# Token block with convolution mixing, feed-forward layers and sixteen-head softmax attention

A Trainium2 kernel in raw Bass, and a series of changes to it. Each change is traced through the code, then its result is given.

Each engine runs its own program, and counting semaphores order the engines against one another and against the DMAs. After the convolution mixer and the first feed-forward layer, queries and keys are split into two parts in `qk_s`, stored to `q_scr` and `k_scr` in DRAM, and loaded per quad of four heads into the three-slot rings `qt` and `kt`. For each of eight quads PE walks 16 steps: it writes score blocks as numbered items into PSUM banks 0, 1 and 3, ACT exponentiates them into the four-slot ring `pexp`, and PE accumulates them with `v4` into `bank(2)`. Before and during this, PE computes 256 units of scores into `pm[0]` and `pm[1]`, which DVE reduces to maxima, and Pool splits these for the softmax shift of each half. `exp_mm` and `exp_done` count items written and read, `m_mm` and `m_read` count units, `pv_mm` counts finished accumulation steps, and `o_copied` counts halves that ACT has moved out of `bank(2)`.

## The inputs

The reference program's inputs, by name, type and shape:

~~~text
L0_attn_a_x: float32 [2, 1024, 128]
L0_attn_a_norm_w: float32 [128]
L0_attn_a_in_w: float32 [512, 128]
L0_attn_a_in_b: float32 [512]
L0_attn_a_dwa_k: float32 [256, 1, 4]
L0_attn_a_dwa_b: float32 [256]
L0_attn_a_A: float32 [256, 16]
L0_attn_a_Bm: float32 [16, 256]
L0_attn_a_sym_k: float32 [256, 1, 9]
L0_attn_a_sym_b: float32 [256]
L0_attn_a_pw_w: float32 [256, 256]
L0_attn_a_pw_b: float32 [256]
L0_attn_a_ha_w: float32 [128, 256]
L0_attn_a_ha_b: float32 [128]
L0_attn_a_hb_w: float32 [128, 256]
L0_attn_a_hb_b: float32 [128]
L0_attn_a_fuse_w: float32 [256, 256]
L0_attn_a_fuse_b: float32 [256]
L0_attn_a_out_w: float32 [128, 256]
L0_attn_a_out_b: float32 [128]
L0_attn_b_qkv_w: float32 [384, 128]
L0_attn_b_qkv_b: float32 [384]
L0_attn_b_out_w: float32 [128, 128]
L0_attn_b_out_b: float32 [128]
L0_ffn_fast_b: float32 [16, 16]
L0_ffn_w_fc: float32 [512, 128]
L0_ffn_w_proj: float32 [128, 512]
L0_ffn_u: float32 [512, 16]
L0_ffn_v: float32 [16, 128]
L0_ffn_gate: float32 []
~~~

## The kernel

This version passes the check below. Parts that the changes do not touch are left out, as marked.

~~~python
from contextlib import ExitStack
import concourse.bass as bass
from concourse import mybir
F32 = mybir.dt.float32
F32R = mybir.dt.float32r
ALU = mybir.AluOpType
ACT = mybir.ActivationFunctionType
AX = mybir.AxisListType
P = 128
B, L, D = 2, 1024, 128
NT = B * L // P
BT = L // P
CH = 512
NCH = B * L // CH
TC = CH // P
DI = 2 * D
KC = DI // P
DS = 16
DC = 4
KS = 9
PAD = 4
LP = L + 2 * PAD
HID = 512
KH = HID // P
RANK = 16
H, HD = 16, 8
QH = 4
GQ = H // QH
NQ = B * GQ
PARTS = 2
PAIRS = QH // 2
TILE = P // 2
QK_ROWS = PARTS * PARTS * HD
ROWS = TILE
SHIFT_ROW = ROWS - PARTS
NBUF = 3
VW = 32
EPS_LN, EPS_RMS = 1e-5, 1e-6
SCALE = float(HD) ** -0.5
STEPS = 2 * BT
NR = 3
NPB = 4
ORDER = "ememaememb"
EBANKS = (0, 1, 3)
MRING = 2
COPY_O_AT = (1, 1)
MS = ORDER.count("m") // 2
HT = QH * TC
NU = HT
LEAD = 8
UNITS = 2 * NQ * NU
TURN_MAX_AT = (5, 2)
TURN_O_AT = 2
STORED = 16 * 2 * PARTS
EXP_HEADS = (2, 3, 0, 1)
PROJECT_AT = (11, 12)
SHIFT = 16 * 2 * PARTS
assert MS * BT == NU and LEAD % MS == 0
assert STEPS % NPB == 0
IN_B, SYM_B, DWA_B, PW_B, HA_B, HB_B, FU_B, NORM = 0, 4, 6, 8, 10, 11, 12, 14
NVEC = 15
BQK = DI + DS
# ... lines 63 to 65 left out
WIDE_IN = 0
IN_ORDER = [(0, 2), (0, 3), (1, 2), (1, 3), (0, 0), (0, 1), (1, 0), (1, 1)]
WIDE_Y = WIDE_IN + 4 * NCH
WIDE_F1 = WIDE_Y + KC * NCH
WIDE_QK = WIDE_F1 + KH * NCH
WIDE_F2 = WIDE_QK + 2 * NCH
def exp_item(n, s, j):
    half, tile = divmod(s, BT)
    maxima = min(2 * NQ, 1 + 2 * n + half + ((tile, j) >= TURN_MAX_AT))
    outputs = max(0, 2 * n - 1 + half + (tile >= TURN_O_AT))
    return (n * STEPS + s) * QH + j + maxima + outputs
def max_item(hn):
    if hn == 0:
        return 0
    n, half = divmod(hn - 1, 2)
    return exp_item(n, half * BT + TURN_MAX_AT[0], TURN_MAX_AT[1]) - 1
def out_item(hn):
    n, half = divmod(hn + 1, 2)
    return exp_item(n, half * BT + TURN_O_AT, 0) - 1
def build(nc, ins, out):
    x_d, norm_w, in_w, in_b, dwa_k, dwa_b, A_d, Bm_d, sym_k, sym_b, pw_w, pw_b, ha_w, ha_b, hb_w, hb_b, \
        fuse_w, fuse_b, out_w, out_b, qkv_w, qkv_b, ao_w, ao_b, fb_d, wfc_d, wproj_d, u_d, v_d, gate_d = ins
    ctx = ExitStack()
    with ctx:
        def sb(name, shape, dt=F32):
            return ctx.enter_context(nc.sbuf_tensor(name, shape, dt))
        def sem(name):
            return ctx.enter_context(nc.semaphore(name))
# ... lines 94 to 169 left out
        qk_s = [attn_f[:, 0:2 * PARTS * CH], gate_f[:, NR * CH:NR * CH + 2 * PARTS * CH]]
        qk_s = [b.rearrange("p (w i c) -> p w i c", w=2, i=PARTS) for b in qk_s]
        u_rows = h[:, :, :].rearrange("p i d -> p (i d)").rearrange("p (b l) -> p b l", b=B)
        tap_bufs = [attn_f[:, i * CH:(i + 1) * CH] for i in range(4)]
        mx = sb("mx", [P, 2, HT])
        mx_s = sb("mx_s", [P, 2, PARTS * HT])
        nm_s = sb("nm_s", [PARTS * HT, P])
        ps = [ctx.enter_context(nc.psum_tensor(f"ps{i}", [P, CH], F32)) for i in range(4)]
        pm = [ctx.enter_context(nc.psum_tensor(f"pm{i}", [P, 2 * CH], F32)) for i in range(MRING)]
        def bank(i):
            return ps[i][:, :] if i < 4 else pm[(i - 4) // 2][:, (i % 2) * CH:(i % 2 + 1) * CH]
        def e_bank(item):
            return bank(EBANKS[item % len(EBANKS)])
        def tap_buf(j):
            return tap_bufs[(j - 1) % 4]
        q_scr = nc.dram_tensor("q_scr", [PARTS, B, GQ * 2 * HD, 2, PAIRS, CH], F32, kind="Internal").ap()
        k_scr = nc.dram_tensor("k_scr", [PARTS, B, GQ * 2 * HD, 2, PAIRS, CH], F32, kind="Internal").ap()
        s_x = [sem(f"s_x{c}") for c in range(NCH)]
        s_w_in, s_w_taps, s_w_mix, s_vec = sem("s_w_in"), sem("s_w_taps"), sem("s_w_mix"), sem("s_vec")
# ... lines 189 to 202 left out
        part0_ready = sem("part0_ready")
        scr_done = [sem(f"scr_done{i}") for i in range(2)]
        qk_in = [sem(f"qk_in{r}") for r in range(NBUF)]
        shift_in, v4_ready = sem("shift_in"), sem("v4_ready")
        exp_mm, exp_done, pv_mm = sem("exp_mm"), sem("exp_done"), sem("pv_mm")
        o_copied = sem("o_copied")
        m_mm, m_read = sem("m_mm"), sem("m_read")
        shift_split, o_turned = sem("shift_split"), sem("o_turned")
        attn_flat = sem("attn_flat")
        ao_biased, stored = sem("ao_biased"), sem("stored")
        x_src = x_d.rearrange("b (i p) d -> p (b i) d", p=P)
        out_dst = out.rearrange("b (i p) d -> p (b i) d", p=P)
        vectors = [(at, v.rearrange("(m p) -> m p", p=P)) for at, v in (
            (IN_B, in_b), (SYM_B, sym_b), (DWA_B, dwa_b), (PW_B, pw_b), (HA_B, ha_b), (HB_B, hb_b), (FU_B, fuse_b),
            (NORM, norm_w))]
        q_k_biases = [(w, i, qkv_b.rearrange("(a x i w d) -> w i a x d", a=1, w=3, d=HD, i=PAIRS)[w, i])
                      for w in range(2) for i in range(PAIRS)]
        block = ctx.enter_context(nc.Block())
        @block.sync
        def _(sp):
            for c in range(NCH):
                sp.dma_start(x[:, TC * c:TC * c + TC, :], x_src[:, TC * c:TC * c + TC, :]).then_inc(s_x[c], 16)
            for at, v in vectors[5:]:
                sp.dma_start(vec_n[at:at + v.shape[0], :], v).then_inc(s_vec, 16)
            for dst, src in ((ksym[:, :, :], sym_k.rearrange("(k p) o t -> p k (o t)", p=P)),
                             (a_n[:, :, :], A_d.rearrange("(k p) s -> p k s", p=P)),
                             (kdwa[:, :, :], dwa_k.rearrange("(k p) o t -> p k (o t)", p=P))):
                sp.dma_start(dst, src).then_inc(s_w_taps, 16)
            sp.dma_start(wfc_n[:, :, :], wfc_d.rearrange("(m p) d -> p m d", p=P)).then_inc(s_w_tern, 16)
            sp.dma_start(wpr_n[:, :], wproj_d).then_inc(s_w_tern, 16)
            for dst, src in ((pw_n[:, :, :], pw_w.rearrange("(k p) c -> p k c", p=P)), (hb_n[:, :], hb_w),
                             (ha_n[:, :], ha_w), (fu_n[:, :, :], fuse_w.rearrange("(k p) c -> p k c", p=P)),
                             (ow_n[:, :], out_w), (bm_n[:, :], Bm_d)):
                sp.dma_start(dst, src).then_inc(s_w_mix, 16)
            for w, i, v in q_k_biases:
                dst = bqk_n[w:w + 1, :].rearrange("a (x d i) -> a i x d", d=HD, i=PAIRS)
                sp.dma_start(dst[:, i, :, :], v, allow_slow_non_contiguous=True).then_inc(s_w_mix, 16)
            sp.dma_start(u_n[:, :, :], u_d.rearrange("(m p) r -> p m r", p=P)).then_inc(s_w_ffn, 16)
            sp.dma_start(v_n[:, :], v_d).then_inc(s_w_ffn, 16)
            sp.dma_start(fb_n[:, :], fb_d).then_inc(s_w_ffn, 16)
            sp.dma_start(gate_n[:, :], gate_d.broadcast_to([RANK, 1])).then_inc(s_w_ffn, 16)
            sp.wait_ge(pads_ready, 5)
            for b in range(B):
                sp.wait_ge(u_read, 2 * (b + 1))
                for t in range(DC):
                    at = PAD + 1 - t
                    sp.dma_start(us[32 * t:32 * t + 32, b, at:at + L],
                                 u_rows[32 * t:32 * t + 32, b, :]).then_inc(us_in[b], 16)
            def store_parts(c):
                b, half = divmod(c, 2)
                for w, scr in ((0, q_scr), (1, k_scr)):
                    sp.wait_ge(wide_read, WIDE_QK + 2 * c + w + 1)
                    for i in range(PARTS):
                        dst = scr[i, b, :, half, :, :]
                        sp.dma_start(dst, qk_s[c % 2][:, w, i, :]).then_inc(scr_done[c % 2], 16)
            def load_quad(n):
                b, g = divmod(n, GQ)
                for hh in range(2):
                    rows = slice((2 * g + hh) * HD, (2 * g + hh + 1) * HD)
                    for i in range(PARTS):
                        at = TILE * hh + i * PARTS * HD
                        src = q_scr[i, b, rows, :, :, :].rearrange("d h j t -> d (h j t)")
                        dst = qt[n % NBUF][at:at + PARTS * HD, :, :, :].bitcast(F32).rearrange("x h j t -> x (h j t)")
                        sp.dma_start(dst, src.unsqueeze(1).broadcast_to([HD, PARTS, PAIRS * L])).then_inc(
                            qk_in[n % NBUF], 16)
                        src = k_scr[:, b, rows, :, :, :].rearrange("r d h j t -> d r (h j t)")
                        dst = kt[n % NBUF][at:at + PARTS * HD, :, :, :].bitcast(F32).rearrange("x h j t -> x (h j t)")
                        sp.dma_start(dst, src).then_inc(qk_in[n % NBUF], 16)
            def load_shift(hn):
                sp.wait_ge(exp_done, max_item(hn) + 1)
                n, half = divmod(hn, 2)
                for hh in range(2):
                    for i in range(PARTS):
                        at = TILE * hh + SHIFT_ROW + i
                        dst = qt[n % NBUF][at:at + 1, half, :, :].bitcast(F32)
                        sp.dma_start(dst.rearrange("a j (c p) -> a (j c) p", p=P),
                                     nm_s[(hh * PARTS + i) * BT:(hh * PARTS + i + 1) * BT, :]).then_inc(shift_in, 16)
            sp.wait_ge(consts_ready, 4 * NBUF)
            store_parts(0)
            store_parts(1)
            for i in range(2):
                sp.wait_ge(scr_done[i], STORED)
            load_quad(0)
            store_parts(2)
            store_parts(3)
            load_quad(1)
            load_shift(0)
            for n in range(NQ):
                if 1 <= n and n + 2 < NQ:
                    sp.wait_ge(exp_mm, exp_item(n - 1, STEPS - 1, QH - 1) + 1)
                    if n + 2 == GQ:
                        for i in range(2):
                            sp.wait_ge(scr_done[i], 2 * STORED)
                    load_quad(n + 2)
                load_shift(2 * n + 1)
# ... lines 298 to 301 left out
            for c in range(NCH):
                sp.wait_ge(tok_read, TOK_F2[c] + 1)
                sp.dma_start(out_dst[:, TC * c:TC * c + TC, :], x[:, TC * c:TC * c + TC, :]).then_inc(stored, 16)
            sp.wait_ge(stored, 16 * NCH)
        @block.gpsimd
        def _(pool):
# ... lines 308 to 311 left out
            for w in range(2):
                for i in range(PAIRS):
                    src = qkv_w.rearrange("(x i w d) e -> w i x d e", w=3, d=HD, i=PAIRS)[w, i]
                    pool.dma_start(qkv_n[i:P:PAIRS, w, :], src).then_inc(s_w_att, 16)
            src = qkv_w.rearrange("(h w d) e -> w h d e", w=3, d=HD)[2]
            pool.dma_start(qkv_n[:, 2, :], src).then_inc(s_w_att, 16)
            pool.dma_start(ao_n[:, :], ao_w).then_inc(s_w_att, 16)
            pool.dma_start(aob_bc[:, :], ao_b.rearrange("(a d) -> a d", a=1).broadcast_to([P, D])).then_inc(s_w_att, 16)
            pool.dma_start(ob_bc[:, :], out_b.rearrange("(a d) -> a d", a=1).broadcast_to([P, D])).then_inc(s_w_att, 16)
            src = qkv_b.rearrange("(a h w d) -> w a h d", a=1, w=3, d=HD)[2].broadcast_to([P, H, HD])
            pool.dma_start(bv_bc[:, :].rearrange("p (h d) -> p h d", d=HD), src).then_inc(s_w_att, 16)
            edges = val[:, :, :, :].rearrange("p b k l -> p (b k) l")
            pool.memset(edges[:, :, 0:PAD], 0.0).then_inc(pads_ready, 1)
# ... lines 325 to 329 left out
            for i in range(NT):
                pool.tensor_scalar(xr[:, i, :], x[:, i, :], xr_c[:, i:i + 1], small[:, 0, 6, i:i + 1],
                                   ALU.mult, ALU.add).then_inc(xr_step, 1)
            pool.wait_ge(s_w_att, 16 * 9)
            for i in range(NT):
                pool.wait_ge(xr_step, i + 1)
                pool.tensor_tensor(xr[:, i, :], xr[:, i, :], ob_bc[:, :], ALU.add).then_inc(xr_ready, 1)
            for j in range(1, KS):
# ... lines 338 to 340 left out
                dst = acc[:, B - 1, KC - 1, CH:L]
                pool.tensor_tensor(dst, dst, tap_buf(j), ALU.add).then_inc(tap_added, 1)
            pool.wait_ge(tap_added, KS - 1)
            for r in range(NBUF):
                for hh in range(2):
                    rows = slice(TILE * hh + QK_ROWS, TILE * hh + ROWS)
                    pool.memset(qt[r][rows, :, :, :].bitcast(F32), 0.0).then_inc(consts_ready, 1)
                    pool.memset(kt[r][rows, :, :, :].bitcast(F32), -1.0).then_inc(consts_ready, 1)
            pool.wait_ge(consts_ready, 4 * NBUF)
            pool.wait_ge(tok_read, TOK_MIX[-1] + 1)
            for r in range(NBUF):
                pool.memset(v4[r][:, :, :, :], 0.0).then_inc(v4_zero, 1)
            pool.wait_ge(v4_zero, NBUF)
            for r in range(NBUF):
                pool.memset(v4[r][:, :, :, HD:HD + 1], 1.0).then_inc(v4_ones, 1)
# ... lines 356 to 362 left out
            def quad_v(n):
                b, g = divmod(n, GQ)
                if n >= NBUF:
                    pool.wait_ge(pv_mm, STEPS * (n - NBUF + 1))
                src = v_tok[:, b * BT:(b + 1) * BT, :].rearrange("p c (g j d) -> p g c j d", g=GQ, d=HD)
                pool.tensor_copy(v4[n % NBUF][:, :, :, 0:HD], src[:, g, :, :, :]).then_inc(v4_ready, 1)
            def split_max(hn):
                half = hn % 2
                pool.wait_ge(m_read, NU * (hn + 1))
                if hn >= 2:
                    pool.wait_ge(exp_mm, max_item(hn - 2) + 1)
                src = mx[:, half, :].rearrange("p (q x) -> p x q", x=2)
                dst = mx_s[:, half, :].rearrange("p (x i q) -> p x i q", x=2, i=PARTS)
                pool.tensor_copy(dst[:, :, 0, :].bitcast(F32R), src).then_inc(shift_step, 1)
                pool.wait_ge(shift_step, hn + 1)
                pool.tensor_tensor(dst[:, :, 1, :].bitcast(F32R), src, dst[:, :, 0, :],
                                   ALU.subtract).then_inc(shift_split, 1)
# ... lines 380 to 389 left out
        def _(act):
# ... lines 391 to 393 left out
            def root(f, lo, hi, k=0):
                act.activation(small[:, f, k + 1, lo:hi], small[:, f, k, lo:hi], ACT.Sqrt).then_inc(std_ready, 1)
            def turn_copy(i):
                c = i % NCH
                act.wait_ge(turn_mm, i + 1)
                act.activation(hT[:, c * CH:(c + 1) * CH], bank(i % 2), ACT.Copy).then_inc(turned, 1)
            def ev(k, dst, src, func=ACT.Copy, **kw):
                act.wait_ge(setup_mm, k)
                act.activation(dst, src, func, **kw).then_inc(setup_ev, 1)
            def flat(w):
                return w[:, :, :].rearrange("p m o -> p (m o)")
# ... lines 405 to 422 left out
            def causal_out(b):
                for q in range(2):
                    act.wait_ge(u_mm, 2 * b + q + 1)
                    act.activation(u_rows[:, b, q * CH:(q + 1) * CH], bank(6 + q), ACT.Copy).then_inc(u_read, 1)
            def tap(j):
                k, src = KC - 1, val[:, B - 1, KC - 1, j + CH:j + L]
                if j == 0:
                    act.activation(acc[:, B - 1, k, CH:L], src, ACT.Identity, scale=ksym[:, k, 0:1],
                                   bias=vcol[:, SYM_B + k:SYM_B + k + 1]).then_inc(tap_ready, 1)
                else:
                    if j > 4:
                        act.wait_ge(tap_added, j - 4)
                    act.activation(tap_buf(j), src, ACT.Identity, scale=ksym[:, k, j:j + 1]).then_inc(tap_ready, 1)
            def silu(b):
                for k in range(KC):
                    if (b, k) == (B - 1, KC - 1):
                        act.wait_ge(tap_added, KS - 1)
                        act.wait_ge(conv_done, 2 * KC * B - 1)
                    else:
                        act.wait_ge(conv_done, 2 * (KC * b + k + 1))
                    act.activation(acc[:, b, k, :], acc[:, b, k, :], ACT.Silu).then_inc(silu_done, 1)
# ... lines 444 to 482 left out
            def stds(f, c):
                act.wait_ge(var_ready, VAR0[f] + c + 1)
                root(f, TC * c, TC * (c + 1))
            def first_parts(c):
                for w in range(2):
                    i = WIDE_QK + 2 * c + w
                    act.wait_ge(wide_mm, i + 1)
                    if c >= 2:
                        act.wait_ge(scr_done[c % 2], STORED * (c // 2))
                    act.activation(qk_s[c % 2][:, w, 0, :].bitcast(F32R), bank(2 + i % 4), ACT.Identity,
                                   bias=xy[:, BQK + w:BQK + w + 1]).then_inc(part0_ready, 1)
            def rectify(c, wide0, sq0):
                for m in range(KH):
                    i, n = wide0 + KH * c + m, KH * c + m
                    act.wait_ge(wide_mm, i + 1)
                    if sq0 + n >= NR:
                        act.wait_ge(sq_ready, sq0 + n - NR + 1)
                    act.activation(relu[:, n % NR, :], bank(2 + i % 4), ACT.Relu).then_inc(wide_read, 1)
# ... lines 501 to 511 left out
            rectify(2, WIDE_F1, 0)
            turn_copy(TURN_QKV)
            stds(2, 1)
            rectify(3, WIDE_F1, 0)
            first_parts(0)
            turn_copy(TURN_QKV + 1)
            stds(2, 2)
            first_parts(1)
            stds(2, 3)
            turn_copy(TURN_QKV + 2)
            first_parts(2)
            turn_copy(TURN_QKV + 3)
            first_parts(3)
            def copy_o(hn):
                act.wait_ge(pv_mm, hn * BT + BT)
                if hn:
                    act.wait_ge(exp_mm, out_item(hn - 1) + 1)
                act.activation(o_sb[:, :], bank(2), ACT.Copy).then_inc(o_copied, 1)
            def copy_max(hn):
                act.wait_ge(exp_mm, max_item(hn) + 1)
                if hn:
                    act.wait_ge(shift_in, hn * SHIFT)
                act.activation(nm_s[:, :], e_bank(max_item(hn))[0:PARTS * HT, 0:P], ACT.Copy).then_inc(exp_done, 1)
            def copy_turned(hn):
                n, half = divmod(hn, 2)
                act.wait_ge(exp_mm, out_item(hn) + 1)
                src = e_bank(out_item(hn)).rearrange("p (c j w) -> p c j w", c=TC, j=QH)
                dst = attn[:, n, :, :].rearrange("p d (j c) -> p c j d", j=QH)[:, TC * half:TC * (half + 1), :, :]
                act.activation(dst, src[:, :, :, 0:HD + 1], ACT.Copy).then_inc(exp_done, 1)
            def quad(n):
                for s in range(STEPS):
                    half, tile = divmod(s, BT)
                    if tile == TURN_O_AT and (n or half):
                        copy_turned(n * 2 + half - 1)
                    if n or s >= NPB:
                        act.wait_ge(pv_mm, n * STEPS + (s - NPB + 1))
                    for j in range(QH):
                        if (tile, j) == TURN_MAX_AT and n * 2 + half + 1 < 2 * NQ:
                            copy_max(n * 2 + half + 1)
                        if (tile, j) == COPY_O_AT and (n or half):
                            copy_o(n * 2 + half - 1)
                        i = exp_item(n, s, j)
                        act.wait_ge(exp_mm, i + 1)
                        act.activation(pexp[s % NPB][:, EXP_HEADS[j], :], e_bank(i), ACT.Exp,
                                       scale=SCALE).then_inc(exp_done, 1)
            copy_max(0)
            for i in range(2):
                act.wait_ge(scr_done[i], 2 * STORED)
            for n in range(NQ):
                quad(n)
            copy_o(2 * NQ - 1)
            stds(3, 0)
            stds(3, 1)
            turn_copy(TURN_F2)
            stds(3, 2)
            turn_copy(TURN_F2 + 1)
            stds(3, 3)
# ... lines 569 to 573 left out
        def _(dve):
            steps = [0]
            def settled(ins):
                steps[0] += 1
                ins.then_inc(dve_step, 1)
                dve.wait_ge(dve_step, steps[0])
            def stats(f, lo, hi):
                for i in range(lo, hi):
                    ins = dve.bn_stats(st[:, f, i, :], x[:, i, :])
                    ins.then_inc(dve_step, 1)
                steps[0] += hi - lo
                dve.wait_ge(dve_step, steps[0])
                for i in range(lo, hi):
                    ins = dve.bn_aggr(mv[:, f, i, :], st[:, f, i, :])
                    ins.then_inc(dve_step, 1)
                steps[0] += hi - lo
                dve.wait_ge(dve_step, steps[0])
                dve.tensor_scalar(small[:, f, 0, lo:hi], mv[:, f, lo:hi, 1], EPS_LN, None,
                                  ALU.add).then_inc(var_ready, 1)
            def chunk_stats(f, c):
                stats(f, TC * c, TC * (c + 1))
            def norm(f, c):
                lo, hi = TC * c, TC * (c + 1)
                dve.wait_ge(std_ready, VAR0[f] + c + 1)
                settled(dve.reciprocal(small[:, f, 2, lo:hi], small[:, f, 1, lo:hi]))
                settled(dve.scalar_tensor_tensor(out=small[:, f, 3, lo:hi], in0=mv[:, f, lo:hi, 0], scalar=-1.0,
                                                 in1=small[:, f, 2, lo:hi], op0=ALU.mult, op1=ALU.mult))
                for i in range(lo, hi):
                    ins = dve.tensor_scalar(h[:, i, :], x[:, i, :], small[:, f, 2, i:i + 1],
                                            small[:, f, 3, i:i + 1], ALU.mult, ALU.add)
                    if i == hi - 1:
                        ins.then_inc(xn_ready, 1)
            for c in range(NCH):
                dve.wait_ge(s_x[c], 16)
                for i in range(TC * c, TC * (c + 1)):
                    dve.bn_stats(st[:, 0, i, :], x[:, i, :]).then_inc(dve_step, 1)
            steps[0] += NT
            for i in range(NT):
                dve.wait_ge(dve_step, steps[0] - NT + i + 1)
                dve.bn_aggr(mv[:, 0, i, :], st[:, 0, i, :]).then_inc(dve_step, 1)
            steps[0] += NT
            dve.wait_ge(dve_step, steps[0])
            settled(dve.tensor_scalar(small[:, 0, 0, :], mv[:, 0, :, 1], EPS_LN, None, ALU.add))
            dve.scalar_tensor_tensor(out=small[:, 0, 1, :], in0=small[:, 0, 0, :], scalar=EPS_RMS,
                                     in1=mv[:, 0, :, 1], op0=ALU.mult, op1=ALU.add).then_inc(var_ready, 1)
            dve.wait_ge(std_ready, 1)
            settled(dve.reciprocal(small[:, 0, 4:6, :], small[:, 0, 2:4, :]))
# ... lines 621 to 649 left out
            steps[0] += 2
            dve.wait_ge(dve_step, steps[0])
            pairs = [(wfc_n[:, m, :], tern_fc[:, m, :], tern_lo[:, m * D:(m + 1) * D], m) for m in range(KH)]
            pairs.append((wpr_n[:, :], tern_pr[:, :], tern_pl[:, :], KH))
            for w, hi, lo, m in pairs:
                dve.tensor_scalar(hi, w, sc[:, 2, m:m + 1], sc[:, 1, m:m + 1], ALU.is_gt,
                                  ALU.mult).then_inc(dve_step, 1)
                dve.tensor_scalar(lo, w, sc[:, 3, m:m + 1], sc[:, 1, m:m + 1], ALU.is_lt,
                                  ALU.mult).then_inc(dve_step, 1)
            steps[0] += 2 * len(pairs)
            dve.wait_ge(dve_step, steps[0])
            dve.tensor_tensor(tern_fc[:, :, :].rearrange("p m d -> p (m d)"),
                              tern_fc[:, :, :].rearrange("p m d -> p (m d)"), tern_lo[:, :],
                              ALU.subtract).then_inc(tern_ready, 1)
            dve.tensor_tensor(tern_pr[:, :], tern_pr[:, :], tern_pl[:, :], ALU.subtract).then_inc(tern_ready, 1)
            def conv(b, streams):
                tap = {}
                for j in range(KS):
                    for k, lo, w in streams:
# ... lines 669 to 672 left out
                        else:
                            dve.wait_ge(dve_step, tap[k, lo])
                            ins = dve.scalar_tensor_tensor(out=dst, in0=src, scalar=ksym[:, k, j:j + 1], in1=dst,
                                                           op0=ALU.mult, op1=ALU.add)
                        if j < KS - 1:
                            steps[0] += 1
                            tap[k, lo] = steps[0]
                            ins.then_inc(dve_step, 1)
                        else:
                            ins.then_inc(conv_done, 2 * w // L)
            def gated(b):
                for q in range(2):
                    for m in range(KC):
                        i = WIDE_Y + (2 * b + q) * KC + m
                        dve.wait_ge(wide_mm, i + 1)
                        dve.scalar_tensor_tensor(out=gate[:, b, m, q * CH:(q + 1) * CH], in0=bank(2 + i % 4),
                                                 scalar=cb[:, m:m + 1], in1=gate[:, b, m, q * CH:(q + 1) * CH],
                                                 op0=ALU.add, op1=ALU.mult).then_inc(wide_read, 1)
            def mixed(c):
                dve.wait_ge(tok_mm, TOK_MIX[c] + 1)
                dve.wait_ge(xr_ready, TC * (c + 1))
                add_tokens(TOK_MIX, c, xr)
            def add_tokens(tok, c, base):
                tiles = slice(TC * c, TC * (c + 1))
                dve.tensor_tensor(x[:, tiles, :].rearrange("p i d -> p (i d)"), bank(6 + tok[c] % 2),
                                  base[:, tiles, :].rearrange("p i d -> p (i d)"), ALU.add).then_inc(tok_read, 1)
            dve.wait_ge(setup_ev, 1)
            dve.wait_ge(wide_read, WIDE_IN + 4)
# ... lines 701 to 707 left out
            def squares(c, wide0, tok):
                for m in range(KH):
                    i = wide0 + KH * c + m
                    dve.wait_ge(wide_read, i + 1)
                    if c >= 2 and m == 0:
                        dve.wait_ge(tok_mm, tok[c - 2] + 1)
                    r = relu[:, (KH * c + m) % NR, :]
                    dve.tensor_tensor(r2_buf[:, c % 2, m, :], r, r, ALU.mult).then_inc(sq_ready, 1)
            def take_tokens(tok, c):
                dve.wait_ge(tok_mm, tok[c] + 1)
                add_tokens(tok, c, x)
            def qkv_out(c):
                tiles = slice(TC * c, TC * (c + 1))
                for w in range(2):
                    i = WIDE_QK + 2 * c + w
                    dve.wait_ge(part0_ready, 2 * c + w + 1)
                    dve.scalar_tensor_tensor(out=qk_s[c % 2][:, w, 1, :].bitcast(F32R), in0=bank(2 + i % 4),
                                             scalar=xy[:, BQK + w:BQK + w + 1], in1=qk_s[c % 2][:, w, 0, :],
                                             op0=ALU.add, op1=ALU.subtract).then_inc(wide_read, 1)
                dve.wait_ge(tok_mm, TOK_V[c] + 1)
                dve.tensor_tensor(v_tok[:, tiles, :], bank(6 + TOK_V[c] % 2).rearrange("p (i d) -> p i d", d=D),
                                  bv_bc[:, :].unsqueeze(1).broadcast_to([P, TC, D]), ALU.add).then_inc(tok_read, 1)
            def mix_stats(c):
                dve.wait_ge(tok_read, TOK_MIX[c] + 1)
                chunk_stats(1, c)
            mix_stats(0)
# ... lines 734 to 741 left out
            mix_stats(3)
            squares(0, WIDE_F1, TOK_F1)
            norm(1, 3)
            for c in range(NCH):
                if c + 1 < NCH:
                    squares(c + 1, WIDE_F1, TOK_F1)
                if c >= 2:
                    qkv_out(c - 2)
                take_tokens(TOK_F1, c)
                dve.wait_ge(tok_read, TOK_F1[c] + 1)
                chunk_stats(2, c)
                norm(2, c)
            qkv_out(2)
            qkv_out(3)
            def unit_max(g):
                hn, u = divmod(g, NU)
                dve.wait_ge(m_mm, g + 1)
                if hn >= 2 and u == 0:
                    dve.wait_ge(shift_split, hn - 1)
                dve.tensor_reduce(mx[:, hn % 2, u:u + 1], pm[g % MRING][:, :], AX.X, ALU.max).then_inc(m_read, 1)
            def sums(quads):
                dve.wait_ge(exp_done, out_item(2 * quads[-1] + 1) + 1)
                q = slice(quads[0], quads[-1] + 1)
                settled(dve.reciprocal(o_rc[:, q, :], attn[:, q, HD, :]))
            def flatten(c, quads):
                b, q = divmod(c, 2)
                dst = h[:, TC * c:TC * (c + 1), :].rearrange("p d (g w) -> p g d w", g=GQ)
                for g in quads:
                    n = GQ * b + g
                    dve.tensor_tensor(dst[:, g, :, :], attn[:, n, TC * q:TC * (q + 1), :],
                                      o_rc[:, n, :].unsqueeze(1).broadcast_to([P, TC, QH * BT]),
                                      ALU.mult).then_inc(attn_flat, 1)
            def projected(c):
                dve.wait_ge(ao_biased, c + 1)
                take_tokens(TOK_AO, c)
                dve.wait_ge(tok_read, TOK_AO[c] + 1)
                chunk_stats(3, c)
# ... lines 779 to 783 left out
            sums(range(GQ, NQ - 1))
            flatten(2, range(GQ - 1))
            flatten(3, range(GQ - 1))
            projected(0)
            projected(1)
            dve.wait_ge(o_turned, 1)
            dve.wait_ge(exp_done, out_item(2 * NQ - 2) + 1)
            o = bank(4).rearrange("p (c j w) -> p c j w", c=TC, j=QH)
            dst = attn[:, NQ - 1, :, :].rearrange("p d (j c) -> p c j d", j=QH)[:, TC:2 * TC, :, :]
            settled(dve.tensor_copy(dst, o[:, :, :, 0:HD + 1]))
            settled(dve.reciprocal(o_rc[:, NQ - 1, :], attn[:, NQ - 1, HD, :]))
            flatten(2, [GQ - 1])
            flatten(3, [GQ - 1])
            norm(3, 0)
            norm(3, 1)
            projected(2)
# ... lines 800 to 808 left out
        def _(pe):
# ... lines 810 to 816 left out
            def turn(i, src):
                if i >= 2:
                    pe.wait_ge(turned, i - 1)
                for t in range(TC):
                    mm = pe.transpose(bank(i % 2)[:, t * P:(t + 1) * P], src(t), ident[:, :])
                mm.then_inc(turn_mm, 1)
            def turn_h(f, i):
                c = i % NCH
                pe.wait_ge(xn_ready, f * NCH + c + 1)
                turn(i, lambda t: h[:, TC * c + t, :])
            def wide(i, pairs):
                if i >= 4:
                    pe.wait_ge(wide_read, i - 3)
                for k, (w, a) in enumerate(pairs):
                    mm = pe.matmul(bank(2 + i % 4), w, a, start=(k == 0), stop=(k == len(pairs) - 1))
                mm.then_inc(wide_mm, 1)
            def tokens(i, pairs):
                if i >= 2:
                    pe.wait_ge(tok_read, i - 1)
                for t in range(TC):
                    group = pairs(t)
                    for k, (a, w) in enumerate(group):
                        mm = pe.matmul(bank(6 + i % 2)[:, t * P:(t + 1) * P], a, w,
                                       start=(k == 0), stop=(k == len(group) - 1))
                mm.then_inc(tok_mm, 1)
            def causal(b):
                for q in range(2):
                    if b:
                        pe.wait_ge(u_read, 2 * (b - 1) + q + 1)
                    for k in range(KC):
                        mm = pe.matmul(bank(6 + q), ua[:, k, :], val[:, b, k, PAD + q * CH:PAD + (q + 1) * CH],
                                       start=(k == 0), stop=(k == KC - 1))
                    mm.then_inc(u_mm, 1)
            def y_mm(b, q, blocks=range(KC)):
                pe.wait_ge(us_in[b], 16 * DC)
                for m in blocks:
                    cols = slice(q * CH, (q + 1) * CH)
                    wide(WIDE_Y + (2 * b + q) * KC + m,
                         [(wb_T[:, k, m * P:(m + 1) * P], acc[:, b, k, cols]) for k in range(KC)]
                         + [(g_T[:, m * P:(m + 1) * P], us[:, b, PAD + q * CH:PAD + (q + 1) * CH])])
# ... lines 857 to 958 left out
            def fc(c, turn0, wide0):
                pe.wait_ge(turned, turn0 + c + 1)
                for m in range(KH):
                    wide(wide0 + KH * c + m, [(fc_T[:, m * P:(m + 1) * P], hT[:, c * CH:(c + 1) * CH])])
            def proj(c, sq0, tok):
                pe.wait_ge(sq_ready, sq0 + KH * (c + 1))
                tokens(tok[c], lambda t: [(r2_buf[:, c % 2, m, t * P:(t + 1) * P], wp_T[:, m, :])
                                            for m in range(KH)])
            def qk(c):
                pe.wait_ge(turned, TURN_QKV + c + 1)
                for w in range(2):
                    wide(WIDE_QK + 2 * c + w, [(att_T[:, w, :], hT[:, c * CH:(c + 1) * CH])])
            def v(c):
                tokens(TOK_V[c], lambda t: [(hT[:, c * CH + t * P:c * CH + (t + 1) * P], att_T[:, 2, :])])
# ... lines 973 to 978 left out
            proj(1, 0, TOK_F1)
            turn_h(2, TURN_QKV)
            fc(3, TURN_F1, WIDE_F1)
            qk(0)
            v(0)
            turn_h(2, TURN_QKV + 1)
            proj(2, 0, TOK_F1)
            qk(1)
            v(1)
            proj(3, 0, TOK_F1)
            turn_h(2, TURN_QKV + 2)
            qk(2)
            v(2)
            turn_h(2, TURN_QKV + 3)
            qk(3)
            v(3)
            def max_mm(g, keys):
                n, half = divmod(g // NU, 2)
                r = n % NBUF
                (pair, c), hh = divmod(g % NU // 2, TC), g % 2
                rows = slice(TILE * hh, TILE * hh + SHIFT_ROW)
                if keys == 0:
                    if g % (2 * NU) == 0:
                        pe.wait_ge(qk_in[r], (n // NBUF + 1) * (16 * 2 * 2 * PARTS))
                    if g >= MRING:
                        pe.wait_ge(m_read, g - (MRING - 1))
                mm = pe.matmul(pm[g % MRING][:, keys * CH:(keys + 1) * CH], qt[r][rows, half, pair, c * P:(c + 1) * P],
                               kt[r][rows, keys, pair, :], start=True, stop=True)
                if keys:
                    mm.then_inc(m_mm, 1)
            def item_free(i):
                if i >= len(EBANKS):
                    pe.wait_ge(exp_done, i - (len(EBANKS) - 1))
            def turn_max(hn):
                pe.wait_ge(shift_split, hn + 1)
                item_free(max_item(hn))
                pe.transpose(e_bank(max_item(hn))[0:PARTS * HT, 0:P], mx_s[:, hn % 2, :],
                             ident[:, :]).then_inc(exp_mm, 1)
            def turn_o(hn):
                pe.wait_ge(o_copied, hn + 1)
                last = hn == 2 * NQ - 1
                if not last:
                    item_free(out_item(hn))
                for t in range(TC):
                    mm = pe.transpose((bank(4) if last else e_bank(out_item(hn)))[:, t * P:(t + 1) * P],
                                      o_sb[:, t * P:(t + 1) * P], ident[:, :])
                mm.then_inc(o_turned if last else exp_mm, 1)
            def pv(r, n, s, part):
                if part == 0:
                    pe.wait_ge(exp_done, exp_item(n, s, QH - 1) + 1)
                    if s == 0:
                        pe.wait_ge(v4_ready, n + 1)
                    hn = n * 2 + s // BT
                    if s % BT == 0 and hn:
                        pe.wait_ge(o_copied, hn)
                cols = slice(part * (CH // 2), (part + 1) * (CH // 2))
                for j in range(QH):
                    mm = pe.matmul(bank(2)[VW * j:VW * (j + 1), cols], v4[r][:, s % BT, j, :],
                                   pexp[s % NPB][:, j, cols], start=(s % BT == 0 and part == 0),
                                   stop=(s % BT == BT - 1 and part == 1), tile_position=(0, VW * j))
                if part == 1:
                    mm.then_inc(pv_mm, 1)
            def project(c):
                pe.wait_ge(attn_flat, (GQ, 2 * GQ, 4 * GQ - 1, 4 * GQ)[c])
                tokens(TOK_AO[c], lambda t: [(h[:, TC * c + t, :], att_T[:, 3, :])])
            def quad(n):
                r, prev = n % NBUF, (n - 1) % NBUF
                for s in range(STEPS):
                    half, tile = divmod(s, BT)
                    hn = n * 2 + half
                    j = 0
                    if tile == 0:
                        pe.wait_ge(shift_in, (hn + 1) * SHIFT)
                    if tile == TURN_O_AT and hn:
                        turn_o(hn - 1)
                    if n == NQ - 1 and s in PROJECT_AT:
                        pe.wait_ge(m_read, UNITS)
                        project(PROJECT_AT.index(s))
                    for at, kind in enumerate(ORDER):
                        if kind == "e":
                            if (tile, j) == TURN_MAX_AT and hn + 1 < 2 * NQ:
                                turn_max(hn + 1)
                            i = exp_item(n, s, j)
                            item_free(i)
                            hh, pair = divmod(EXP_HEADS[j], PAIRS)
                            rows = slice(TILE * hh, TILE * hh + ROWS)
                            keys = kt[r][rows, tile // TC, pair, tile % TC * P:(tile % TC + 1) * P]
                            pe.matmul(e_bank(i), keys, qt[r][rows, half, pair, :], start=True,
                                      stop=True).then_inc(exp_mm, 1)
                            j += 1
                        elif kind in "ab" and s:
                            pv(r, n, s - 1, "ab".index(kind))
                        elif kind in "ab" and n:
                            pv(prev, n - 1, STEPS - 1, "ab".index(kind))
                        elif kind == "m":
                            m = ORDER[:at].count("m")
                            g = n * 2 * NU + NU + LEAD + s * MS + m // 2
                            if g < UNITS:
                                max_mm(g, m % 2)
            pe.wait_ge(turned, TURN_QKV + NCH)
            pe.wait_ge(wide_read, WIDE_QK + 2 * NCH)
            pe.wait_ge(tok_read, TOK_V[-1] + 1)
# ... lines 1081 to 1102 left out
_INS = ['L0_attn_a_x', 'L0_attn_a_norm_w', 'L0_attn_a_in_w', 'L0_attn_a_in_b', 'L0_attn_a_dwa_k', 'L0_attn_a_dwa_b',
# ... lines 1104 to 1108 left out
def kernel(**inputs):
# ... lines 1110 to 1114 left out
    for name in _INS:
# ... lines 1116 to 1119 left out
        args.append(nc.dram_tensor(f"in_{name}", a.shape, mybir.dt.from_np(a.dtype), kind="ExternalInput").ap())
    out = nc.dram_tensor("out", (B, L, D), F32, kind="ExternalOutput").ap()
# ... lines 1122 to 1125 left out
~~~

## The check

Each version is built for the chip and then run in the instruction-level simulator with its race detector on. The run must end, and the outputs must be finite and agree with the reference within bounds. A version can fail by a data race (a PSUM bank conflict among them), a semaphore race, a deadlock, NaN or inf, wrong values, a read of memory that it has not written, or a refusal by the build. The simulator fills memory that was never written with NaN and refuses most reads of bytes that still belong to an earlier tile.

## Change 1, to the kernel above

~~~diff
--- before.py
+++ after.py
@@ -41,9 +41,10 @@
 NR = 3
 NPB = 4
 ORDER = "ememaememb"
+ORDER_FIRST = "ememabemem"
 EBANKS = (0, 1, 3)
 MRING = 2
-COPY_O_AT = (1, 1)
+COPY_O_AT = (0, 2)
 MS = ORDER.count("m") // 2
 HT = QH * TC
 NU = HT
@@ -52,7 +53,7 @@
 TURN_MAX_AT = (5, 2)
 TURN_O_AT = 2
 STORED = 16 * 2 * PARTS
-EXP_HEADS = (2, 3, 0, 1)
+LAST_UNIT_STEP = (NU - LEAD) // MS
 PROJECT_AT = (11, 12)
 SHIFT = 16 * 2 * PARTS
 assert MS * BT == NU and LEAD % MS == 0
@@ -74,6 +75,8 @@
     maxima = min(2 * NQ, 1 + 2 * n + half + ((tile, j) >= TURN_MAX_AT))
     outputs = max(0, 2 * n - 1 + half + (tile >= TURN_O_AT))
     return (n * STEPS + s) * QH + j + maxima + outputs
+def exp_heads(n, s):
+    return (2, 3, 0, 1) if (n, s) < MORE_AT else (2, 0, 3, 1)
 def max_item(hn):
     if hn == 0:
         return 0
@@ -82,6 +85,13 @@
 def out_item(hn):
     n, half = divmod(hn + 1, 2)
     return exp_item(n, half * BT + TURN_O_AT, 0) - 1
+MORE_AT = (NQ - 1, LAST_UNIT_STEP + 2)
+MORE = exp_item(*MORE_AT, 0)
+def item_bank(i):
+    if i < MORE:
+        return EBANKS[i % 3], i - 3
+    ring = [EBANKS[(MORE + k) % 3] for k in range(3)] + [4, 5]
+    return ring[(i - MORE) % 5], i - (3 if i < MORE + 3 else 5)
 def build(nc, ins, out):
     x_d, norm_w, in_w, in_b, dwa_k, dwa_b, A_d, Bm_d, sym_k, sym_b, pw_w, pw_b, ha_w, ha_b, hb_w, hb_b, \
         fuse_w, fuse_b, out_w, out_b, qkv_w, qkv_b, ao_w, ao_b, fb_d, wfc_d, wproj_d, u_d, v_d, gate_d = ins
@@ -173,13 +183,14 @@
         tap_bufs = [attn_f[:, i * CH:(i + 1) * CH] for i in range(4)]
         mx = sb("mx", [P, 2, HT])
         mx_s = sb("mx_s", [P, 2, PARTS * HT])
+        m_half = [attn_f[:, (5 + i) * CH // 2 * 1:(5 + i) * CH // 2 + CH] for i in range(2)]
         nm_s = sb("nm_s", [PARTS * HT, P])
         ps = [ctx.enter_context(nc.psum_tensor(f"ps{i}", [P, CH], F32)) for i in range(4)]
         pm = [ctx.enter_context(nc.psum_tensor(f"pm{i}", [P, 2 * CH], F32)) for i in range(MRING)]
         def bank(i):
             return ps[i][:, :] if i < 4 else pm[(i - 4) // 2][:, (i % 2) * CH:(i % 2 + 1) * CH]
         def e_bank(item):
-            return bank(EBANKS[item % len(EBANKS)])
+            return bank(item_bank(item)[0])
         def tap_buf(j):
             return tap_bufs[(j - 1) % 4]
         q_scr = nc.dram_tensor("q_scr", [PARTS, B, GQ * 2 * HD, 2, PAIRS, CH], F32, kind="Internal").ap()
@@ -206,7 +217,7 @@
         shift_in, v4_ready = sem("shift_in"), sem("v4_ready")
         exp_mm, exp_done, pv_mm = sem("exp_mm"), sem("exp_done"), sem("pv_mm")
         o_copied = sem("o_copied")
-        m_mm, m_read = sem("m_mm"), sem("m_read")
+        m_mm, m_copied, m_read = sem("m_mm"), sem("m_copied"), sem("m_read")
         shift_split, o_turned = sem("shift_split"), sem("o_turned")
         attn_flat = sem("attn_flat")
         ao_biased, stored = sem("ao_biased"), sem("stored")
@@ -552,9 +563,15 @@
                             copy_o(n * 2 + half - 1)
                         i = exp_item(n, s, j)
                         act.wait_ge(exp_mm, i + 1)
-                        act.activation(pexp[s % NPB][:, EXP_HEADS[j], :], e_bank(i), ACT.Exp,
+                        act.activation(pexp[s % NPB][:, exp_heads(n, s)[j], :], e_bank(i), ACT.Exp,
                                        scale=SCALE).then_inc(exp_done, 1)
-            copy_max(0)
+            for g in range(NU + LEAD):
+                act.wait_ge(m_mm, g + 1)
+                if g >= 2:
+                    act.wait_ge(m_read, g - 1)
+                act.activation(m_half[g % 2], pm[g % MRING][:, 0:CH], ACT.Copy).then_inc(m_copied, 1)
+                if g == NU + 3:
+                    copy_max(0)
             for i in range(2):
                 act.wait_ge(scr_done[i], 2 * STORED)
             for n in range(NQ):
@@ -758,6 +775,12 @@
                 dve.wait_ge(m_mm, g + 1)
                 if hn >= 2 and u == 0:
                     dve.wait_ge(shift_split, hn - 1)
+                if g < NU + LEAD:
+                    dve.wait_ge(m_copied, g + 1)
+                    dve.scalar_tensor_tensor(out=m_half[g % 2], in0=pm[g % MRING][:, CH:2 * CH], scalar=1.0,
+                                             in1=m_half[g % 2], op0=ALU.mult, op1=ALU.max,
+                                             accum_out=mx[:, hn % 2, u:u + 1]).then_inc(m_read, 1)
+                    return
                 dve.tensor_reduce(mx[:, hn % 2, u:u + 1], pm[g % MRING][:, :], AX.X, ALU.max).then_inc(m_read, 1)
             def sums(quads):
                 dve.wait_ge(exp_done, out_item(2 * quads[-1] + 1) + 1)
@@ -1007,8 +1030,11 @@
                 if keys:
                     mm.then_inc(m_mm, 1)
             def item_free(i):
-                if i >= len(EBANKS):
-                    pe.wait_ge(exp_done, i - (len(EBANKS) - 1))
+                before = item_bank(i)[1]
+                if MORE + 3 <= i < MORE + 5:
+                    pe.wait_ge(m_read, UNITS)
+                elif before >= 0:
+                    pe.wait_ge(exp_done, before + 1)
             def turn_max(hn):
                 pe.wait_ge(shift_split, hn + 1)
                 item_free(max_item(hn))
@@ -1054,13 +1080,14 @@
                     if n == NQ - 1 and s in PROJECT_AT:
                         pe.wait_ge(m_read, UNITS)
                         project(PROJECT_AT.index(s))
-                    for at, kind in enumerate(ORDER):
+                    order = ORDER if tile else ORDER_FIRST
+                    for at, kind in enumerate(order):
                         if kind == "e":
                             if (tile, j) == TURN_MAX_AT and hn + 1 < 2 * NQ:
                                 turn_max(hn + 1)
                             i = exp_item(n, s, j)
                             item_free(i)
-                            hh, pair = divmod(EXP_HEADS[j], PAIRS)
+                            hh, pair = divmod(exp_heads(n, s)[j], PAIRS)
                             rows = slice(TILE * hh, TILE * hh + ROWS)
                             keys = kt[r][rows, tile // TC, pair, tile % TC * P:(tile % TC + 1) * P]
                             pe.matmul(e_bank(i), keys, qt[r][rows, half, pair, :], start=True,
@@ -1071,7 +1098,7 @@
                         elif kind in "ab" and n:
                             pv(prev, n - 1, STEPS - 1, "ab".index(kind))
                         elif kind == "m":
-                            m = ORDER[:at].count("m")
+                            m = order[:at].count("m")
                             g = n * 2 * NU + NU + LEAD + s * MS + m // 2
                             if g < UNITS:
                                 max_mm(g, m % 2)
~~~

The change passes the first NU + LEAD units through ACT copies into m_half, which DVE combines with the other half of pm, and it reorders first steps and enlarges the late item ring. Two things are to be checked: whether m_half[0] and m_half[1] lie in separate columns of attn_f, and whether the stores counted by scr_done[0] have finished reading qk_s[0] before ACT writes m_half.

`m_half[0]` starts at column 5 * 512 // 2 = 1280 and `m_half[1]` at 6 * 512 // 2 = 1536, each 512 wide. They cover 1280 to 1791 and 1536 to 2047, so 256 columns are shared. ACT fills unit 1's half without a wait on `m_read`, which starts at `g >= 2`, so it can overwrite columns that DVE still reads for unit 0.

`qk_s[0]` is columns 0 to 2047 of `attn_f`, with the key parts from 1024 on, so both halves lie inside it. `store_parts(0)` and `store_parts(2)` each issue four DMAs from it, bringing `scr_done[0]` to 64 and then 128. ACT's last wait on it before the new loop is in `first_parts(2)`, for `STORED * (c // 2)` = 64; the wait for `2 * STORED` stands after the loop. `m_mm` adds no order: `max_mm` waits for `qk_in[0]`, whose loads sp issues before `store_parts(2)`.

Unit 0's copy therefore overwrites key columns that chunk 2's stores may still be reading. This is met before the overlap of the two halves, which needs unit 1.

Verdict: it fails with a data race.

Result: the version failed with a data race.

~~~text
RaceCondition: Single-core race (core 0)
WRITE(attn) without proper synchronization with prior op READ(attn) that updates scr_done0 to 112, but this WRITE only waited on scr_done0 >= 64. The prior op is SDMA packets on HWDGE queue of SP (qSPDynamicHW) engines 0,1,2,3,4,5,6,7,8,9,10,11,12,13,14,15 (#52 on engine 0).
Prior Instruction I-116 :  SP DMACopy wait:S[wide_read]>=46 out=[dt.float32@k_scr_set+131072:[[2048, 64], [512, 2], [1, 512]]] in=[dt.float32@attn_set+1024:[[2304, 128], [1, 1], [1, 512]]] queue=qSPDynamicHW mode=Copy oob_is_err=True cce_op=AluOpType.bypass single_packet=False ant_dge_precooked=False  update:S[scr_done0]+=16
[cut]
~~~

## Change 2, to the kernel above

This one passes the check and is taken as given; a later change starts from it.

~~~diff
--- before.py
+++ after.py
@@ -218,6 +218,23 @@
         q_k_biases = [(w, i, qkv_b.rearrange("(a x i w d) -> w i a x d", a=1, w=3, d=HD, i=PAIRS)[w, i])
                       for w in range(2) for i in range(PAIRS)]
         block = ctx.enter_context(nc.Block())
+        def load_q(queue, n):
+            b, g = divmod(n, GQ)
+            for hh in range(2):
+                for i in range(PARTS):
+                    at = TILE * hh + i * PARTS * HD
+                    src = q_scr[i, b, (2 * g + hh) * HD:(2 * g + hh + 1) * HD, :, :, :].rearrange("d h j t -> d (h j t)")
+                    dst = qt[n % NBUF][at:at + PARTS * HD, :, :, :].bitcast(F32).rearrange("x h j t -> x (h j t)")
+                    queue.dma_start(dst, src.unsqueeze(1).broadcast_to([HD, PARTS, PAIRS * L])).then_inc(
+                        qk_in[n % NBUF], 16)
+        def load_k(queue, n):
+            b, g = divmod(n, GQ)
+            for hh in range(2):
+                src = k_scr[:, b, (2 * g + hh) * HD:(2 * g + hh + 1) * HD, :, :, :].rearrange("r d h j t -> d r (h j t)")
+                for i in range(PARTS):
+                    at = TILE * hh + i * PARTS * HD
+                    dst = kt[n % NBUF][at:at + PARTS * HD, :, :, :].bitcast(F32).rearrange("x h j t -> x (h j t)")
+                    queue.dma_start(dst, src).then_inc(qk_in[n % NBUF], 16)
         @block.sync
         def _(sp):
             for c in range(NCH):
~~~

## Change 3, to the kernel above

~~~diff
--- before.py
+++ after.py
@@ -41,9 +41,10 @@
 NR = 3
 NPB = 4
 ORDER = "ememaememb"
+ORDER_FIRST = "ememabemem"
 EBANKS = (0, 1, 3)
 MRING = 2
-COPY_O_AT = (1, 1)
+COPY_O_AT = (0, 2)
 MS = ORDER.count("m") // 2
 HT = QH * TC
 NU = HT
@@ -52,7 +53,7 @@
 TURN_MAX_AT = (5, 2)
 TURN_O_AT = 2
 STORED = 16 * 2 * PARTS
-EXP_HEADS = (2, 3, 0, 1)
+LAST_UNIT_STEP = (NU - LEAD) // MS
 PROJECT_AT = (11, 12)
 SHIFT = 16 * 2 * PARTS
 assert MS * BT == NU and LEAD % MS == 0
@@ -74,6 +75,8 @@
     maxima = min(2 * NQ, 1 + 2 * n + half + ((tile, j) >= TURN_MAX_AT))
     outputs = max(0, 2 * n - 1 + half + (tile >= TURN_O_AT))
     return (n * STEPS + s) * QH + j + maxima + outputs
+def exp_heads(n, s):
+    return (2, 3, 0, 1) if (n, s) < MORE_AT else (2, 0, 3, 1)
 def max_item(hn):
     if hn == 0:
         return 0
@@ -82,6 +85,13 @@
 def out_item(hn):
     n, half = divmod(hn + 1, 2)
     return exp_item(n, half * BT + TURN_O_AT, 0) - 1
+MORE_AT = (NQ - 1, LAST_UNIT_STEP + 2)
+MORE = exp_item(*MORE_AT, 0)
+def item_bank(i):
+    if i < MORE:
+        return EBANKS[i % 3], i - 3
+    ring = [EBANKS[(MORE + k) % 3] for k in range(3)] + [4, 5]
+    return ring[(i - MORE) % 5], i - (3 if i < MORE + 3 else 5)
 def build(nc, ins, out):
     x_d, norm_w, in_w, in_b, dwa_k, dwa_b, A_d, Bm_d, sym_k, sym_b, pw_w, pw_b, ha_w, ha_b, hb_w, hb_b, \
         fuse_w, fuse_b, out_w, out_b, qkv_w, qkv_b, ao_w, ao_b, fb_d, wfc_d, wproj_d, u_d, v_d, gate_d = ins
@@ -179,7 +189,7 @@
         def bank(i):
             return ps[i][:, :] if i < 4 else pm[(i - 4) // 2][:, (i % 2) * CH:(i % 2 + 1) * CH]
         def e_bank(item):
-            return bank(EBANKS[item % len(EBANKS)])
+            return bank(item_bank(item)[0])
         def tap_buf(j):
             return tap_bufs[(j - 1) % 4]
         q_scr = nc.dram_tensor("q_scr", [PARTS, B, GQ * 2 * HD, 2, PAIRS, CH], F32, kind="Internal").ap()
@@ -552,7 +562,7 @@
                             copy_o(n * 2 + half - 1)
                         i = exp_item(n, s, j)
                         act.wait_ge(exp_mm, i + 1)
-                        act.activation(pexp[s % NPB][:, EXP_HEADS[j], :], e_bank(i), ACT.Exp,
+                        act.activation(pexp[s % NPB][:, exp_heads(n, s)[j], :], e_bank(i), ACT.Exp,
                                        scale=SCALE).then_inc(exp_done, 1)
             copy_max(0)
             for i in range(2):
@@ -1007,8 +1017,11 @@
                 if keys:
                     mm.then_inc(m_mm, 1)
             def item_free(i):
-                if i >= len(EBANKS):
-                    pe.wait_ge(exp_done, i - (len(EBANKS) - 1))
+                before = item_bank(i)[1]
+                if MORE + 3 <= i < MORE + 5:
+                    pe.wait_ge(m_read, UNITS)
+                elif before >= 0:
+                    pe.wait_ge(exp_done, before + 1)
             def turn_max(hn):
                 pe.wait_ge(shift_split, hn + 1)
                 item_free(max_item(hn))
@@ -1054,13 +1067,14 @@
                     if n == NQ - 1 and s in PROJECT_AT:
                         pe.wait_ge(m_read, UNITS)
                         project(PROJECT_AT.index(s))
-                    for at, kind in enumerate(ORDER):
+                    order = ORDER if tile else ORDER_FIRST
+                    for at, kind in enumerate(order):
                         if kind == "e":
                             if (tile, j) == TURN_MAX_AT and hn + 1 < 2 * NQ:
                                 turn_max(hn + 1)
                             i = exp_item(n, s, j)
                             item_free(i)
-                            hh, pair = divmod(EXP_HEADS[j], PAIRS)
+                            hh, pair = divmod(exp_heads(n, s)[j], PAIRS)
                             rows = slice(TILE * hh, TILE * hh + ROWS)
                             keys = kt[r][rows, tile // TC, pair, tile % TC * P:(tile % TC + 1) * P]
                             pe.matmul(e_bank(i), keys, qt[r][rows, half, pair, :], start=True,
@@ -1071,7 +1085,7 @@
                         elif kind in "ab" and n:
                             pv(prev, n - 1, STEPS - 1, "ab".index(kind))
                         elif kind == "m":
-                            m = ORDER[:at].count("m")
+                            m = order[:at].count("m")
                             g = n * 2 * NU + NU + LEAD + s * MS + m // 2
                             if g < UNITS:
                                 max_mm(g, m % 2)
~~~

The change gives the first step of each half its own order, moves copy_o earlier, reorders late heads and extends the late item ring with banks 4 and 5. Two things are to be checked: whether pv for the preceding half's last step is issued before any PE wait that depends on copy_o, and whether pm[0] is fully read before items MORE+3 and MORE+4 overwrite it.

ACT now calls `copy_o` in tile 0 ahead of the exponential for j = 2, and it waits for `pv_mm` at `hn * BT + BT`. The last of those increments comes from part 1 of `pv` for the preceding half's last step. PE issues it in tile 0 at "ab" of "ememabemem", after items j = 0 and 1. Before that point `item_free` reaches at least three items back, `pv` part 0 waits for the previous step's last exponential, and `max_mm` waits for DVE. ACT issues all those items before `copy_o`. PE's waits on `o_copied` come in tile 1 (the new half's first `pv`) and tile 2 (`turn_o`).

`LAST_UNIT_STEP` is 4, so `MORE_AT` is (7, 6) and `MORE` is 502. Unit 255, the last, is issued in step 3 of quad 7. Items 505 and 506 take banks 4 and 5, both in `pm[0]`, and for them `item_free` waits for `m_read` at 256, one increment per unit read. Items 502 to 504 wait for 499 to 501, and items from 507 on for `i - 5`, the previous holder of their bank. `turn_o(15)`, which writes `bank(4)` at the end, waits for `o_copied` at 16, which ACT raises after its last exponential. PE and ACT both take the head from `exp_heads`.

Verdict: it passes the check.

Result: the version passed the check.

## Change 4, on top of change 3

~~~diff
--- before.py
+++ after.py
@@ -1017,11 +1017,8 @@
                 if keys:
                     mm.then_inc(m_mm, 1)
             def item_free(i):
-                before = item_bank(i)[1]
-                if MORE + 3 <= i < MORE + 5:
-                    pe.wait_ge(m_read, UNITS)
-                elif before >= 0:
-                    pe.wait_ge(exp_done, before + 1)
+                if i >= len(EBANKS):
+                    pe.wait_ge(exp_done, i - (len(EBANKS) - 1))
             def turn_max(hn):
                 pe.wait_ge(shift_split, hn + 1)
                 item_free(max_item(hn))
~~~

The change makes item_free wait on exp_done at a distance of three items for every item from 3 on, while item_bank keeps its five-bank ring. Two things are to be checked: whether DVE's last reads of pm[0] are ordered before PE writes items into banks 4 and 5, and whether the three-item wait covers the previous item of every bank in the ring.

Banks 4 and 5 are the two halves of `pm[0]`, and with `MORE` = 502 items 505 and 506 are the first to use them. `item_free` holds no `m_read` wait any more. Earlier, in quad 7 at tile 5 before j = 2, PE issues `turn_max(15)` as item 499. It waits for `shift_split` at 16, and the sixteenth increment comes from `split_max(15)`, which first waits for `m_read` at `NU * (hn + 1)` = 256. DVE raises `m_read` once per unit read, so unit 254, the last in `pm[0]`, has been read before item 499 and hence before item 505.

The ring is banks 1, 3, 0, 4, 5. A wait for `exp_done` at `i - 2` covers items up to `i - 3`. Items 502 to 504 follow 499 to 501 in the same banks. Items 505 and 506 have no earlier item in theirs. From 507 on the previous item is `i - 5`, older than `i - 3`.

The longer wait closes no circle: in tile 0, item j = 1 waits for the preceding step's j = 2, which ACT handles before `copy_o`.

Verdict: it passes the check.

Result: the version passed the check.

## Change 5, on top of change 2

~~~diff
--- before.py
+++ after.py
@@ -273,18 +273,8 @@
                         dst = scr[i, b, :, half, :, :]
                         sp.dma_start(dst, qk_s[c % 2][:, w, i, :]).then_inc(scr_done[c % 2], 16)
             def load_quad(n):
-                b, g = divmod(n, GQ)
-                for hh in range(2):
-                    rows = slice((2 * g + hh) * HD, (2 * g + hh + 1) * HD)
-                    for i in range(PARTS):
-                        at = TILE * hh + i * PARTS * HD
-                        src = q_scr[i, b, rows, :, :, :].rearrange("d h j t -> d (h j t)")
-                        dst = qt[n % NBUF][at:at + PARTS * HD, :, :, :].bitcast(F32).rearrange("x h j t -> x (h j t)")
-                        sp.dma_start(dst, src.unsqueeze(1).broadcast_to([HD, PARTS, PAIRS * L])).then_inc(
-                            qk_in[n % NBUF], 16)
-                        src = k_scr[:, b, rows, :, :, :].rearrange("r d h j t -> d r (h j t)")
-                        dst = kt[n % NBUF][at:at + PARTS * HD, :, :, :].bitcast(F32).rearrange("x h j t -> x (h j t)")
-                        sp.dma_start(dst, src).then_inc(qk_in[n % NBUF], 16)
+                load_q(sp, n)
+                load_k(sp, n)
             def load_shift(hn):
                 sp.wait_ge(exp_done, max_item(hn) + 1)
                 n, half = divmod(hn, 2)
@@ -299,7 +289,7 @@
             store_parts(1)
             for i in range(2):
                 sp.wait_ge(scr_done[i], STORED)
-            load_quad(0)
+            load_k(sp, 0)
             store_parts(2)
             store_parts(3)
             load_quad(1)
@@ -532,8 +522,12 @@
             rectify(3, WIDE_F1, 0)
             first_parts(0)
             turn_copy(TURN_QKV + 1)
+            first_parts(1)
             stds(2, 2)
-            first_parts(1)
+            act.wait_ge(consts_ready, 4 * NBUF)
+            for i in range(2):
+                act.wait_ge(scr_done[i], STORED)
+            load_q(act, 0)
             stds(2, 3)
             turn_copy(TURN_QKV + 2)
             first_parts(2)
@@ -733,14 +727,15 @@
             def take_tokens(tok, c):
                 dve.wait_ge(tok_mm, tok[c] + 1)
                 add_tokens(tok, c, x)
-            def qkv_out(c):
-                tiles = slice(TC * c, TC * (c + 1))
+            def second_parts(c):
                 for w in range(2):
                     i = WIDE_QK + 2 * c + w
                     dve.wait_ge(part0_ready, 2 * c + w + 1)
                     dve.scalar_tensor_tensor(out=qk_s[c % 2][:, w, 1, :].bitcast(F32R), in0=bank(2 + i % 4),
                                              scalar=xy[:, BQK + w:BQK + w + 1], in1=qk_s[c % 2][:, w, 0, :],
                                              op0=ALU.add, op1=ALU.subtract).then_inc(wide_read, 1)
+            def v_out(c):
+                tiles = slice(TC * c, TC * (c + 1))
                 dve.wait_ge(tok_mm, TOK_V[c] + 1)
                 dve.tensor_tensor(v_tok[:, tiles, :], bank(6 + TOK_V[c] % 2).rearrange("p (i d) -> p i d", d=D),
                                   bv_bc[:, :].unsqueeze(1).broadcast_to([P, TC, D]), ALU.add).then_inc(tok_read, 1)
@@ -762,14 +757,19 @@
             for c in range(NCH):
                 if c + 1 < NCH:
                     squares(c + 1, WIDE_F1, TOK_F1)
-                if c >= 2:
-                    qkv_out(c - 2)
+                if c == 2:
+                    second_parts(0)
+                    v_out(0)
+                    second_parts(1)
                 take_tokens(TOK_F1, c)
                 dve.wait_ge(tok_read, TOK_F1[c] + 1)
                 chunk_stats(2, c)
                 norm(2, c)
-            qkv_out(2)
-            qkv_out(3)
+                if c == 2:
+                    v_out(1)
+            for c in range(2, NCH):
+                second_parts(c)
+                v_out(c)
             def unit_max(g):
                 hn, u = divmod(g, NU)
                 dve.wait_ge(m_mm, g + 1)
@@ -999,8 +999,8 @@
             qk(0)
             v(0)
             turn_h(2, TURN_QKV + 1)
+            qk(1)
             proj(2, 0, TOK_F1)
-            qk(1)
             v(1)
             proj(3, 0, TOK_F1)
             turn_h(2, TURN_QKV + 2)
~~~

The change issues quad 0's query loads from ACT and its key loads from sp, and moves the chunk 1 projection and its split parts earlier. Two things are to be checked: whether ACT's wait on scr_done before load_q depends on nothing that ACT issues later, and whether qk_in[0] reaches quad 0's count only after the loads of both queues have landed.

ACT waits for both `scr_done` counts at 64, which are the four DMAs each of `store_parts(0)` and `store_parts(1)`. For these sp needs `wide_read` through `WIDE_QK` + 4, raised by `second_parts(0)` and `second_parts(1)` on DVE, which need `part0_ready` through 4. `first_parts(0)` and `first_parts(1)` raise it, and both now precede the wait on ACT. `qk(1)` needs `turn_copy(TURN_QKV + 1)` and `rectify(3)`, also earlier on ACT. On DVE `second_parts(1)` stands before `chunk_stats(2, 2)`, and ACT issues `first_parts(1)` before `stds(2, 2)`, so neither waits for the other's later work. `v_out(0)` needs `v(0)`, which PE issues ahead of `qk(1)`.

`load_k(sp, 0)` issues four DMAs into `kt[0]` and `load_q(act, 0)` four into `qt[0]`. Eight times 16 is 128, exactly what `max_mm` awaits for quad 0, so no increment of either queue may be missing. The two queues write different buffers. The next load into slot 0, quad 3, waits on `exp_mm` for quad 0's last item.

Verdict: it passes the check.

Result: the version passed the check.

## Change 6, on top of change 5

~~~diff
--- before.py
+++ after.py
@@ -289,7 +289,7 @@
             store_parts(1)
             for i in range(2):
                 sp.wait_ge(scr_done[i], STORED)
-            load_k(sp, 0)
+            load_quad(0)
             store_parts(2)
             store_parts(3)
             load_quad(1)
~~~

The change has sp call load_quad(0) in place of load_k(sp, 0), while ACT still calls load_q(act, 0). Two things are to be checked: whether qk_in[0] reaches the count that max_mm awaits only when every load of quad 0 has landed, and whether all DMA writes to the same rows of qt[0] are ordered against one another.

`load_quad(0)` issues `load_q(sp, 0)` and `load_k(sp, 0)`, eight DMAs of 16, so sp alone raises `qk_in[0]` by 128. ACT's `load_q(act, 0)` adds 64, for a total of 192, while `max_mm` awaits 128. The eight query loads of the two queues make 128 with no row of `kt[0]` landed, so the count no longer proves that quad 0 is complete.

Both query calls write the same rows of `qt[0]`: 0 to 31 and 64 to 95. Each queue first waits for `consts_ready` and for `scr_done` at 64, which orders it after the stores. No wait on `qk_in[0]` stands between the two calls. The Trainium skill, "DMA: Bandwidth & Descriptors", states that only a waited completion semaphore orders DMAs, so the two writes to `qt[0]` race.

Their bytes are equal, so either order leaves the same values in `qt[0]`; the surplus count would not be harmless. The write pair is met first: PE reaches `max_mm` only after `wide_read` at `WIDE_QK + 2 * NCH`, which needs `first_parts(3)`, behind ACT's `load_q`.

Verdict: it fails with a data race.

Result: the version failed with a data race.

~~~text
RaceCondition: Single-core race (core 0)
WRITE(qt0) without proper synchronization with prior op WRITE(qt0) that updates qk_in0 to 16, but this WRITE only waited on qk_in0 >= 0. Both are SDMA packets (numbered per (queue, engine) ring, over the whole run, in the order their producers registered them): prior is packets on HWDGE queue of SP (qSPDynamicHW) engines 0,1,2,3,4,5,6,7 (#42 on engine 0); current is packets on HWDGE queue of Activation (qActDynamicHW) engines 0,1,2,3,4,5,6,7 (#6 on engine 0): different DMA queues, and nothing but a waited semaphore orders packets across queues. Remedy: wait the earlier DMA's semaphore before i [cut]
[cut]
~~~
